# Reordering the TensorE step (projection, z, state projection, conv transposes, C transposes) around the shared PSUM banks, with the matching ScalarE and VectorE orders

A Trainium2 kernel in raw Bass, reviewed for correctness before it was run.

## The reference

~~~python
import numpy as np
import jax
import jax.numpy as jnp
def _softmax(x, axis=-1):
    return jax.nn.softmax(x, axis=axis)
def _gelu(x):
    return jax.nn.gelu(x, approximate=True)
def _silu(x):
    return jax.nn.silu(x)
def _sigmoid(x):
    return jax.nn.sigmoid(x)
def _layernorm(x, axis=-1, eps=1e-05):
    m = jnp.mean(x, axis=axis, keepdims=True)
    v = jnp.var(x, axis=axis, keepdims=True)
    return (x - m) / jnp.sqrt(v + eps)
def _scatter_add(tgt, idx, src, axis=0):
    return tgt.at[idx].add(src)
def _segment_sum(src, seg, n):
    return jax.ops.segment_sum(src, seg, n)
kernel_name = 'mk_seq_postln_d1_jaxref_r4_a4bc7a'
def setup_inputs(seed: int=0):
    np.random.seed(seed)
    _w = jnp.asarray
    def _L0_attn_setup():
        import jax, jax.numpy as jnp
        import numpy as np
        D_MODEL, D_STATE, D_CONV, D_INNER = (256, 16, 4, 512)
        BATCH, SEQ = (4, 512)
        def silu(v):
            return v * jax.nn.sigmoid(v)
        key = jax.random.key(seed)
        ks = jax.random.split(key, 7)
        x = jax.random.normal(ks[0], (BATCH, SEQ, D_MODEL), dtype=jnp.float32)
        s = 0.02
        W_in = jax.random.normal(ks[1], (D_MODEL, 2 * D_INNER), dtype=jnp.float32) * s
        conv_w = jax.random.normal(ks[2], (D_INNER, 1, D_CONV), dtype=jnp.float32) * s
        conv_b = jax.random.normal(ks[3], (D_INNER,), dtype=jnp.float32) * s
        W_xproj = jax.random.normal(ks[4], (D_INNER, 2 * D_STATE + 1), dtype=jnp.float32) * s
        A_log = jnp.log(jnp.tile(jnp.arange(1, D_STATE + 1, dtype=jnp.float32), (D_INNER, 1)))
        D = jnp.ones((D_INNER,), dtype=jnp.float32)
        W_out = jax.random.normal(ks[5], (D_INNER, D_MODEL), dtype=jnp.float32) * s
        return {'x': x, 'W_in': W_in, 'conv_w': conv_w, 'conv_b': conv_b, 'W_xproj': W_xproj, 'A_log': A_log, 'D': D, 'W_out': W_out}
    _L0_attn_in = _L0_attn_setup()
    def _L0_ffn_setup():
        import jax, jax.numpy as jnp
        import numpy as np
        BLOCK = 16
        _GRID = jnp.array([0.0, 0.5, 1.0, 1.5, 2.0, 3.0, 4.0, 6.0], dtype=jnp.float32)
        _MID = jnp.array([0.25, 0.75, 1.25, 1.75, 2.5, 3.5, 5.0], dtype=jnp.float32)
        def fp4_quant_dequant(x):
            shape = x.shape
            xb = x.reshape(shape[:-1] + (shape[-1] // BLOCK, BLOCK))
            scale = jnp.max(jnp.abs(xb), axis=-1, keepdims=True) / 6.0
            scale = jnp.maximum(scale, jnp.float32(1e-12))
            xn = xb / scale
            idx = jnp.searchsorted(_MID, jnp.abs(xn))
            q = _GRID[idx] * jnp.sign(xn) * scale
            return q.reshape(shape)
        def fp4_linear(x, w):
            xq = fp4_quant_dequant(x)
            wq = fp4_quant_dequant(w)
            return jnp.einsum('bsk,nk->bsn', xq, wq)
        key = jax.random.key(seed)
        k1, k2, k3, k4 = jax.random.split(key, 4)
        H, I = (256, 704)
        x = jax.random.normal(k1, (4, 1024, H), dtype=jnp.float32)
        w_gate = jax.random.normal(k2, (I, H), dtype=jnp.float32) * 0.02
        w_up = jax.random.normal(k3, (I, H), dtype=jnp.float32) * 0.02
        w_down = jax.random.normal(k4, (H, I), dtype=jnp.float32) * 0.02
        return {'x': x, 'w_gate': w_gate, 'w_up': w_up, 'w_down': w_down}
    _L0_ffn_in = _L0_ffn_setup()
    _d = {'L0_attn_x': _L0_attn_in['x'], 'L0_attn_W_in': _L0_attn_in['W_in'], 'L0_attn_conv_w': _L0_attn_in['conv_w'], 'L0_attn_conv_b': _L0_attn_in['conv_b'], 'L0_attn_W_xproj': _L0_attn_in['W_xproj'], 'L0_attn_A_log': _L0_attn_in['A_log'], 'L0_attn_D': _L0_attn_in['D'], 'L0_attn_W_out': _L0_attn_in['W_out'], 'L0_ffn_w_gate': _L0_ffn_in['w_gate'], 'L0_ffn_w_up': _L0_ffn_in['w_up'], 'L0_ffn_w_down': _L0_ffn_in['w_down']}
    _x0 = _d['L0_attn_x']
    _d['L0_attn_x'] = jax.random.normal(jax.random.fold_in(jax.random.key(seed), 1), (8, 2048, 256), dtype=_x0.dtype)
    del _x0
    return _d
def reference(L0_attn_x, L0_attn_W_in, L0_attn_conv_w, L0_attn_conv_b, L0_attn_W_xproj, L0_attn_A_log, L0_attn_D, L0_attn_W_out, L0_ffn_w_gate, L0_ffn_w_up, L0_ffn_w_down):
    def _L0_attn_ref(x, W_in, conv_w, conv_b, W_xproj, A_log, D, W_out):
        import jax, jax.numpy as jnp
        import numpy as np
        D_MODEL, D_STATE, D_CONV, D_INNER = (256, 16, 4, 512)
        BATCH, SEQ = (4, 512)
        def silu(v):
            return v * jax.nn.sigmoid(v)
        B, L, _ = x.shape
        xz = x @ W_in
        x_proj, z = jnp.split(xz, 2, axis=-1)
        xc = jax.lax.conv_general_dilated(x_proj.transpose(0, 2, 1), conv_w, window_strides=(1,), padding=[(D_CONV - 1, 0)], feature_group_count=D_INNER, dimension_numbers=('NCH', 'OIH', 'NCH'))
        x_conv = silu((xc + conv_b[None, :, None]).transpose(0, 2, 1))
        ssm = x_conv @ W_xproj
        delta = jax.nn.softplus(ssm[..., 0])
        Bm = ssm[..., 1:1 + D_STATE]
        Cm = ssm[..., 1 + D_STATE:]
        deltaB = delta[..., None] * Bm
        h_mean = jnp.einsum('bld,bln->bdn', x_conv, deltaB) / L
        y = jnp.einsum('bdn,bln->bld', h_mean, Cm)
        y = y + D[None, None, :] * x_conv
        y = y * silu(z)
        return y @ W_out
    def _L0_ffn_ref(x, w_gate, w_up, w_down):
        import jax, jax.numpy as jnp
        import numpy as np
        BLOCK = 16
        _GRID = jnp.array([0.0, 0.5, 1.0, 1.5, 2.0, 3.0, 4.0, 6.0], dtype=jnp.float32)
        _MID = jnp.array([0.25, 0.75, 1.25, 1.75, 2.5, 3.5, 5.0], dtype=jnp.float32)
        def fp4_quant_dequant(x):
            shape = x.shape
            xb = x.reshape(shape[:-1] + (shape[-1] // BLOCK, BLOCK))
            scale = jnp.max(jnp.abs(xb), axis=-1, keepdims=True) / 6.0
            scale = jnp.maximum(scale, jnp.float32(1e-12))
            xn = xb / scale
            idx = jnp.searchsorted(_MID, jnp.abs(xn))
            q = _GRID[idx] * jnp.sign(xn) * scale
            return q.reshape(shape)
        def fp4_linear(x, w):
            xq = fp4_quant_dequant(x)
            wq = fp4_quant_dequant(w)
            return jnp.einsum('bsk,nk->bsn', xq, wq)
        gate = fp4_linear(x, w_gate)
        y = fp4_linear(x, w_up)
        h = jax.nn.silu(gate) * y
        return fp4_linear(h, w_down)
    x = L0_attn_x
    x = _layernorm(x + _L0_attn_ref(x, L0_attn_W_in, L0_attn_conv_w, L0_attn_conv_b, L0_attn_W_xproj, L0_attn_A_log, L0_attn_D, L0_attn_W_out), axis=-1)
    x = _layernorm(x + _L0_ffn_ref(x, L0_ffn_w_gate, L0_ffn_w_up, L0_ffn_w_down), axis=-1)
    return x
_drawn_inputs = setup_inputs
def setup_inputs(seed=0):
    import zlib
    import numpy as np
    out = dict(_drawn_inputs(seed))
    spreads = {'L0_attn_D': (1.0, 0.6)}
    factors = {'L0_attn_W_in': 8.0,
     'L0_attn_conv_w': 8.0,
     'L0_attn_conv_b': 8.0,
     'L0_attn_W_xproj': 8.0,
     'L0_attn_W_out': 8.0}
    for name, (base, spread) in spreads.items():
        noise = np.random.default_rng([zlib.crc32(name.encode()), seed]).standard_normal(out[name].shape)
        drawn = base * np.exp(spread * noise) if base else spread * noise
        out[name] = jnp.asarray(drawn.astype(out[name].dtype))
    for name, factor in factors.items():
        out[name] = (out[name] * factor).astype(out[name].dtype)
    return out
~~~

## The kernel before

This version passed the check below.

Parts that the change does not touch are left out, as marked.

~~~python
from contextlib import ExitStack
import concourse.bass as bass
from concourse import mybir
ALU = mybir.AluOpType
ACT = mybir.ActivationFunctionType
AX_X = mybir.AxisListType.X
F32 = mybir.dt.float32
F32R = mybir.dt.float32r
BF16 = mybir.dt.bfloat16
I32 = mybir.dt.int32
P = 128
TPS = 4
ST = TPS * P
EPS = 1e-5
QB = 16
TWO22 = 4194304.0
TIE = 1.0 - 2.0 ** -24
HALF_STEP = 1.5 * TWO22
NO_SIGN = 0x7FFFFFFF
def at_least(eng, sem, value):
    if isinstance(value, int) and value <= 0:
        return
    eng.wait_ge(sem, value)
def capped(value, top):
    return min(value, top) if isinstance(value, int) else value
def block_kernel(nc, x, W_in, conv_w, conv_b, W_xproj, D_skip, W_out, w_gate, w_up, w_down, out):
    B, L, DM = x.shape
    DI = W_in.shape[1] // 2
    NS = (W_xproj.shape[1] - 1) // 2
    NX = W_xproj.shape[1]
    KC = conv_w.shape[2]
    FF = w_gate.shape[0]
    KM = DM // P
    NB = DI // P
    SPS = L // ST
    NSUP = B * SPS
    NT = NSUP * TPS
    FC = FF // P
    FR = FF - FC * P
    H3 = 3 * NS
    QX = DM // QB
    QH = FF // QB
# ... lines 43 to 46 left out
    with ExitStack() as ctx:
        def sb(name, shape, dt=F32):
            return ctx.enter_context(nc.sbuf_tensor(name, shape, dt))
        def sem(name):
            return ctx.enter_context(nc.semaphore(name))
# ... lines 52 to 106 left out
        pgu = ctx.enter_context(nc.psum_tensor("pgu", [P, 3 * 512], F32))
        pa = ctx.enter_context(nc.psum_tensor("pa", [P, 512], F32))
        pb = ctx.enter_context(nc.psum_tensor("pb", [P, 512], F32))
        pc = ctx.enter_context(nc.psum_tensor("pc", [P, 512], F32))
        pd = ctx.enter_context(nc.psum_tensor("pd", [P, 512], F32))
        pe_ = ctx.enter_context(nc.psum_tensor("pe_", [P, 512], F32))
# ... lines 113 to 187 left out
        NWEIGHTS = 11
        flat_sz = szr[:, :, :, :].rearrange("p a b c -> p (a b c)")
        flat_xc = xcr[:, :, :, :].rearrange("p a b c -> p (a b c)")
        GW = (FC + 1) * DM
# ... lines 192 to 218 left out
        def wait_apart(eng, *waits):
            waits = [(sm, v if isinstance(v, int) else eng.to_reg(v)) for sm, v in waits
                     if not (isinstance(v, int) and v <= 0)]
            eng.wait_ge(id_ready, 2)
            for sm, v in waits:
                eng.wait_ge(sm, v)
        def exists(number, top=NT):
            return not isinstance(number, int) or 0 <= number < top
        def ring_place(s, j):
            if j > 0:
                return j - 1, s
            return NB - 1, ((s + SPS - 1) % SPS if isinstance(s, int) else s - 1)
        def late_y(j, s):
            return j == 0 and isinstance(s, int) and s == 0
        def tail_here(j, s, sg):
            return exists(sg - 1, NSUP) and j == (0 if late_y(0, s) else 1)
        block = ctx.enter_context(nc.Block())
        @block.sync
        def _(q):
            q.dma_start(raw_in.rearrange("p (k n) -> p k n", k=KM),
                        W_in.rearrange("(k p) n -> p k n", p=P)).then_inc(w_landed, 16)
            for raw, w in ((raw_g, w_gate), (raw_u, w_up)):
                v = raw.rearrange("p (c k) -> p c k", c=FC + 1)
                q.dma_start(v[:, 0:FC, :], w[0:FC * P, :].rearrange("(c p) k -> p c k", p=P))\
                    .then_inc(w_landed, 16)
                q.dma_start(v[0:FR, FC, :], w[FC * P:FF, :]).then_inc(w_landed, 16)
            q.dma_start(raw_d.rearrange("p (m k) -> p m k", m=KM),
                        w_down.rearrange("(m p) k -> p m k", p=P)).then_inc(w_landed, 16)
            q.dma_start(wout[:, :, :], W_out.rearrange("(c p) n -> p c n", p=P)).then_inc(w_landed, 16)
            q.dma_start(wxp[:, :, :], W_xproj.rearrange("(c p) n -> p c n", p=P)).then_inc(w_landed, 16)
            q.dma_start(cw[:, :, :], conv_w.rearrange("(c p) a k -> p c (a k)", p=P)).then_inc(w_landed, 16)
            with nc.allow_non_contiguous_dma(reason="512 values, once"):
# ... lines 251 to 253 left out
            def body(i, sg, b, s):
                for j in range(TPS):
# ... lines 256 to 264 left out
                    if exists(v):
                        jb, sb_ = ring_place(s, j)
                        wait_apart(q, (xc_ready, v + 1), (yd_done, w))
                        q.dma_start(xcr[:, jb, sb_, :], xcs[:, jb % 2, :]).then_inc(xc_saved[jb % 2], 16)
                    if exists(tz):
                        q.wait_ge(out_ready, tz + 1)
                        q.dma_start(of[tz], outb[:, j % 2, :]).then_inc(out_saved[j % 2], 16)
            walk(body, q.Fori, last=2)
            for k in range(2):
                q.wait_ge(out_saved[k], 16 * (NT // 2))
        @block.gpsimd
        def _(pool):
            pool.memset(ident[:, :], 0.0).then_inc(id_zero, 1)
            pool.wait_ge(id_zero, 1)
            pool.affine_select(out=ident[:, :], in_=ident[:, :], compare_op=ALU.not_equal, fill=1.0,
# ... lines 280 to 286 left out
            def gate(i, j, s, w):
                pool.wait_ge(yd_done, w + 1)
                pool.wait_ge(z_ready, w + 1)
                pool.tensor_tensor(g[:, s % 2, j, :], g[:, s % 2, j, :], szr[:, j, s, :], ALU.mult)\
                    .then_inc(g_ready, 1)
            def body(i, sg, b, s):
                for j in range(TPS):
# ... lines 294 to 303 left out
                    if j == 0 and exists(v):
                        st = sg - 1
                        wait_apart(pool, (ssm_added, 4 * st + 4), (ct_pe, st))
                        c_in = ssm[:, :, 1 + NS:NX]
                        c2 = ccat[:, :, :].rearrange("p t (a n) -> p t a n", a=3)
# ... lines 309 to 313 left out
                    if exists(to):
                        wait_apart(pool, (mv1_done, to + 1), (r1_ready, to))
                        pool.tensor_scalar(rs1[:, :], mv1[:, 1:2], EPS, None, ALU.add).then_inc(rs1_eps, 1)
                        pool.wait_ge(rs1_eps, to + 1)
                        pool.tensor_tensor(rs1[:, :], rs1[:, :], nhalf[:, :], ALU.pow).then_inc(rs1_done, 1)
                        wait_apart(pool, (rs1_done, to + 1))
                        pool.tensor_scalar(nm1[:, :], mv1[:, 0:1], rs1[:, :], -1.0, ALU.mult, ALU.mult)\
                            .then_inc(nm1_done, 1)
                    if p1:
                        wait_apart(pool, (conv, 3 * u))
                        if isinstance(s, int) and s == 0:
                            pool.memset(xps[:, 0:KC - 1], 0.0).then_inc(hist_set, 1)
                        else:
                            pool.tensor_copy(xps[:, 0:KC - 1], hist[:, j, :]).then_inc(hist_set, 1)
                        wait_apart(pool, (hist_set, u + 1), (xp_copied, u + 1), (xc_ready, u))
                        pool.tensor_copy(hist[:, j, :], xps[:, ST:ST + KC - 1])
                        pool.tensor_scalar(acc[:, :], xps[:, KC - 1:KC - 1 + ST], cw[:, j, KC - 1:KC],
                                           cb[:, j:j + 1], ALU.mult, ALU.add).then_inc(tap_done, 1)
                    if exists(tg):
                        pool.wait_ge(hq_link, 6 * tg + 6)
                        pool.tensor_tensor(blocks(hbuf[:, FF:2 * FF]), blocks(hnq[:, :]),
                                           spread(qsh[:, 1, :]), ALU.mult).then_inc(hprod_done, 1)
                    if exists(td):
# ... lines 337 to 341 left out
                        pool.tensor_scalar(nm2[:, :], mv2[:, 0:1], rs2[:, :], -1.0, ALU.mult, ALU.mult)\
                            .then_inc(nm2_done, 1)
                    if p2 and late_y(j, s):
                        gate(i, j, s, w)
            walk(body, pool.Fori)
        def weight_groups():
            groups = []
            for n, base in ((0, 0), (1, FF)):
                for k in range(KM):
                    rows = [(c, P if c < FC else FR) for c in range(FC + 1)]
                    for part in (rows[0:4], rows[4:]):
                        pieces = [(quant_w[n][0:m, c * DM + k * P:c * DM + (k + 1) * P], m)
                                  for c, m in part]
                        width = sum(m for _, m in part)
                        lo = base + part[0][0] * P
                        groups.append((P, pieces, wgu_hi[:, k, lo:lo + width], wgu_lo[:, k, lo:lo + width]))
            for c in range(FC + 1):
                m = P if c < FC else FR
                pieces = [(quant_w[2][:, h * FF + c * P:h * FF + c * P + m], P) for h in range(KM)]
                groups.append((m, pieces, wd_hi[0:m, c, :], wd_lo[0:m, c, :]))
            return groups
        W_GROUPS = weight_groups()
        W_NEEDS = [1] * 4 + [2] * 4 + [3] * (FC + 1)
        @block.tensor
        def _(pe):
            pe.wait_ge(id_ready, 2)
            for n, (rows, pieces, _, _) in enumerate(W_GROUPS):
                bank = (pa, pb)[n % 2]
                pe.wait_ge(wq_ready, W_NEEDS[n])
                at_least(pe, wt_lo, n - 1)
                at = 0
                for src, m in pieces:
                    mm = pe.transpose(bank[0:rows, at:at + m], src, ident[0:src.shape[0], 0:src.shape[0]])
                    at += m
                mm.then_inc(wt_pe, 1)
            pe.wait_ge(wt_lo, len(W_GROUPS))
            pe.wait_ge(win_l, 1)
            pe.wait_ge(w_landed, 16 * NWEIGHTS)
            def split_product(bank, n, pairs):
                for m, (lhsT, rhs) in enumerate(pairs):
                    mm = pe.matmul(bank, lhsT, rhs, start=(m == 0), stop=(m == len(pairs) - 1))
                return mm
            def y_product(j, s, b, i, w, ssm_before):
                wait_apart(pe, (h_ready, b + 1), (ct_ready, i + 1), (yd_done, w), (ssm_added, ssm_before))
                pe.matmul(pc[:, :], hcat[:, j * P:(j + 1) * P], ctr[:, s, :], start=True, stop=True)\
                    .then_inc(y_pe, 1)
            def projection(bank, cols):
                return split_product(bank, ST, [(win_hi[:, k, cols], xt_hi[:, k, :]) for k in range(KM)]
                                     + [(win_hi[:, k, cols], xt_lo[:, k, :]) for k in range(KM)]
                                     + [(win_lo[:, k, cols], xt_hi[:, k, :]) for k in range(KM)])
            def z_product(j, s, u, sg):
                at_least(pe, z_ready, u)
                if j == 0:
                    pe.wait_ge(xt_l, 2 * sg + 2)
                projection(pb[:, :], slice(DI + j * P, DI + (j + 1) * P)).then_inc(z_pe, 1)
            def partial_state(sg, y_before, xp_before, xct_before):
                pe.wait_ge(dB_ready, sg)
                pe.wait_ge(xct_copied, 4 * sg)
                pe.wait_ge(ssm_added, 4 * sg)
                at_least(pe, yd_done, y_before)
                for t in range(TPS):
                    mm = pe.matmul(pc[0:H3, :], dB[:, t, :], xct[:, t, :],
                                   start=(t == 0), stop=(t == TPS - 1))
                mm.then_inc(h_pe, 1)
                wait_apart(pe, (cc_ready, sg), (xp_copied, xp_before), (xct_copied, xct_before))
                for t in range(TPS):
                    mm = pe.transpose(pa[0:H3, t * P:(t + 1) * P], ccat[:, t, :], ident[:, :])
                mm.then_inc(ct_pe, 1)
            def output_projection(i, j, s, to, td):
                pe.wait_ge(g_ready, 4 * i)
                at_least(pe, hqT_hi, 2 * td + 2)
                at_least(pe, hqT_lo, 2 * td + 2)
                at_least(pe, r_done, to)
                for c in range(NB):
                    mm = pe.matmul(pd[:, 0:DM], g[:, (s + 1) % 2, c, j * P:(j + 1) * P],
                                   wout[:, c, :], start=(c == 0), stop=(c == NB - 1))
                mm.then_inc(o_pe, 1)
            def transposed_x(td, tx):
                pe.wait_ge(xprod_done, tx + 1)
                at_least(pe, hqT_hi, 2 * td + 1)
                at_least(pe, hqT_lo, 2 * td + 1)
                at_least(pe, xqT_lo, tx)
                for c in range(KM):
                    mm = pe.transpose(pe_[:, c * P:(c + 1) * P], xqs[:, c * P:(c + 1) * P], ident[:, :])
                mm.then_inc(xq_pe, 1)
            def body(i, sg, b, s):
                for j in range(TPS):
                    u, w = 4 * sg + j, 4 * i + j
                    v, to, tx, tg, td, tz = u - 1, w - 4, w - 5, w - 6, w - 7, w - 8
                    p1, p2 = exists(sg, NSUP), exists(i, NSUP)
                    jb = (j - 1) % NB
                    if j == 0 and p1:
                        pe.wait_ge(xin_landed, 16 * (sg + 1))
                        at_least(pe, xp_copied, u)
                        at_least(pe, z_ready, u)
                        for k in range(KM):
                            for t in range(TPS):
                                mm = pe.transpose((pa, pb)[k][:, t * P:(t + 1) * P],
                                                  xin[:, t, k * P:(k + 1) * P], ident[:, :])
                            mm.then_inc(xt_pe, 1)
                    if p2 and not late_y(j, s):
                        y_product(j, s, b, i, w, capped(v, NT))
                    if exists(tg):
                        pe.wait_ge(xqT_hi, tg + 1)
                        pe.wait_ge(xqT_lo, tg + 1)
                        at_least(pe, h_done, tg)
                        for lo in range(0, 2 * FF, 512):
                            hi_ = min(lo + 512, 2 * FF)
                            pairs = [(xqT[:, k, :], wgu_hi[:, k, lo:hi_]) for k in range(KM)] \
                                + [(xqT[:, k, :], wgu_lo[:, k, lo:hi_]) for k in range(KM)] \
                                + [(xqT[:, KM + k, :], wgu_hi[:, k, lo:hi_]) for k in range(KM)]
                            mm = split_product(pgu[:, lo:hi_], hi_ - lo, pairs)
                        mm.then_inc(gu_pe, 1)
                    if exists(td):
                        pe.wait_ge(hprod_done, td + 1)
                        at_least(pe, xqT_hi, capped(tx, NT))
                        at_least(pe, xqT_lo, capped(tx, NT))
                        for n in range(4):
                            mm = pe.transpose(pe_[:, n * P:(n + 1) * P],
                                              hbuf[:, FF + n * P:FF + (n + 1) * P], ident[:, :])
                        mm.then_inc(hq_pe, 1)
                        at_least(pe, r_done, capped(to, NT))
                        at_least(pe, r2_done, td)
                        for n in range(4, FC + 1):
                            mm = pe.transpose(pd[:, (n - 4) * P:(n - 3) * P],
                                              hbuf[:, FF + n * P:FF + (n + 1) * P], ident[:, :])
                        mm.then_inc(hq_pe, 1)
                    if not late_y(j, s) and p1:
                        z_product(j, s, u, sg)
                    if j == 1 and exists(to):
                        output_projection(i, j, s, to, td)
                    if j == 1 and exists(tx):
                        transposed_x(td, tx)
                    if j == 1 and tail_here(j, s, sg):
                        partial_state(sg, w + 1, u, v)
                    if exists(v):
                        pe.wait_ge(xc_ready, v + 1)
                        if j == 1:
                            at_least(pe, ct_ready, sg)
                        pe.wait_ge(xp_copied, v + 1)
                        if j == 0 and p1:
                            pe.wait_ge(xt_l, 2 * sg + 1)
                        for t in range(TPS):
                            mm = pe.transpose(pa[:, t * P:(t + 1) * P], xcs[:, jb % 2, t * P:(t + 1) * P],
                                              ident[:, :])
                        mm.then_inc(xct_pe, 1)
                        at_least(pe, yd_done, w if late_y(j, s) else w + 1)
                        at_least(pe, ssm_added, v)
                        if j == 1:
                            at_least(pe, h_added, sg)
                        for t in range(TPS):
                            mm = pe.matmul(pc[:, t * NX:(t + 1) * NX], xcs[:, jb % 2, t * P:(t + 1) * P],
                                           wxp[:, jb, :], start=True, stop=True)
                        mm.then_inc(ssm_pe, 1)
                    if j != 1 and exists(tx):
                        transposed_x(td, tx)
                    if j != 1 and exists(to):
                        output_projection(i, j, s, to, td)
                    if p1:
                        if j == 0:
                            pe.wait_ge(xt_l, 2 * sg + 2)
                        at_least(pe, xct_copied, u)
                        projection(pa[:, :], slice(j * P, (j + 1) * P)).then_inc(xp_pe, 1)
                    if exists(td):
                        pe.wait_ge(hqT_hi, 2 * td + 2)
                        pe.wait_ge(hqT_lo, 2 * td + 2)
                        pe.wait_ge(r_done, capped(to + 1, NT))
                        pairs = []
                        for c in range(FC + 1):
                            m_ = P if c < FC else FR
                            pairs += [(hqT[0:m_, c, :], wd_hi[0:m_, c, :]),
                                      (hqT[0:m_, c, :], wd_lo[0:m_, c, :]),
                                      (hqT[0:m_, FC + 1 + c, :], wd_hi[0:m_, c, :])]
                        split_product(pd[:, 0:DM], DM, pairs).then_inc(dn_pe, 1)
                    if j == 0 and tail_here(j, s, sg):
                        partial_state(sg, w, u + 1 if p1 else u, u)
                    if p2 and late_y(j, s):
                        y_product(j, s, b, i, w, u)
                    if late_y(j, s) and p1:
                        z_product(j, s, u, sg)
            walk(body, pe.Fori)
        @block.scalar
        def _(act):
            act.wait_ge(w_landed, 16 * NWEIGHTS)
            act.activation(win_hi[:, :, :].rearrange("p k n -> p (k n)"), raw_in, ACT.Copy).then_inc(win_h, 1)
            for n, (rows, pieces, hi, _) in enumerate(W_GROUPS):
                act.wait_ge(wt_pe, n + 1)
                act.activation(hi, (pa, pb)[n % 2][0:rows, 0:hi.shape[1]], ACT.Copy).then_inc(wt_hi, 1)
            def silu_table():
                act.activation(warm[:, :], ident[:, 0:1], ACT.Silu)
            def silu_z(i, j, s, u, w):
                act.wait_ge(z_pe, u + 1)
                if exists(i, NSUP):
                    act.wait_ge(g_ready, w + 1)
                act.activation(szr[:, j, s, :], pb[:, :], ACT.Silu).then_inc(z_ready, 1)
            def xc_copy(j, jb, v):
                act.wait_ge(xct_pe, v + 1)
                act.activation(xct[:, :, jb * P:(jb + 1) * P],
                               pa[:, :].rearrange("p (t n) -> p t n", t=TPS), ACT.Copy)\
                    .then_inc(xct_copied, 1)
            def c_copy(j, s, sg):
                act.wait_ge(ct_pe, sg)
                act.activation(ctr[:, ring_place(s, 0)[1], :], pa[0:H3, :], ACT.Copy).then_inc(ct_ready, 1)
            def softplus(sg):
                st = sg - 1
                act.wait_ge(ssm_added, 4 * st + 4)
                at_least(act, d_ready, st)
                act.activation(sp[:, 0, :], ssm[:, :, 0], ACT.Abs).then_inc(sp_link, 1)
# ... lines 550 to 553 left out
            def body(i, sg, b, s):
                for j in range(TPS):
                    u, w = 4 * sg + j, 4 * i + j
                    v, to, tx, tg, td, tz = u - 1, w - 4, w - 5, w - 6, w - 7, w - 8
                    p1 = exists(sg, NSUP)
                    jb = (j - 1) % NB
                    if j == 0 and p1:
                        for k in range(KM):
                            act.wait_ge(xt_pe, 2 * sg + k + 1)
                            act.activation(xt_hi[:, k, :], (pa, pb)[k][:, :], ACT.Copy).then_inc(xt_h, 1)
                    if exists(td):
                        act.wait_ge(hq_pe, 2 * td + 1)
                        act.activation(hqT[:, 0:4, :], pe_[:, :].rearrange("p (c n) -> p c n", c=4), ACT.Copy)\
                            .then_inc(hqT_hi, 1)
                        act.wait_ge(hq_pe, 2 * td + 2)
                        act.activation(hqT[:, 4:6, :], pd[:, 0:2 * P].rearrange("p (c n) -> p c n", c=2),
                                       ACT.Copy).then_inc(hqT_hi, 1)
                    if exists(tg):
                        act.wait_ge(gu_pe, tg + 1)
                        at_least(act, hq_link, 6 * tg)
                        act.activation(hbuf[:, 0:FF], pgu[:, 0:FF], ACT.Silu).then_inc(sg_ready, 1)
                    if exists(tx):
                        act.wait_ge(xq_link, 6 * tx + 4)
                        act.activation(xbig[:, :], xv[:, :], ACT.Abs, scale=TWO22).then_inc(xbig_ready, 1)
                    if exists(v):
                        act.wait_ge(conv, 3 * v + 3)
                        at_least(act, ssm_pe, v - 1)
                        at_least(act, xc_saved[jb % 2], 16 * (2 * (sg - (1 if j == 0 else 0)) + jb // 2))
                        act.activation(xcs[:, jb % 2, :], acc[:, :], ACT.Silu).then_inc(xc_ready, 1)
                    if exists(tz):
                        act.wait_ge(nm2_done, tz + 1)
                        at_least(act, out_saved[j % 2], 16 * (2 * i + j // 2 - 4))
                        act.activation(outb[:, j % 2, :], r2[:, :], ACT.Identity, bias=nm2[:, :],
                                       scale=rs2[:, :]).then_inc(out_ready, 1)
                    if j != 1 and exists(v):
                        xc_copy(j, jb, v)
                    if exists(tx):
                        act.wait_ge(xq_pe, tx + 1)
                        act.activation(xqT[:, 0:KM, :], pe_[:, 0:DM].rearrange("p (c n) -> p c n", c=KM), ACT.Copy)\
                            .then_inc(xqT_hi, 1)
                    if j == 0 and exists(v) and late_y(j, s):
                        softplus(sg)
                    if not late_y(j, s) and p1:
                        silu_z(i, j, s, u, w)
                    if exists(tg):
                        act.wait_ge(hq_link, 6 * tg + 4)
                        act.activation(hbuf[:, 0:FF], hbuf[:, FF:2 * FF], ACT.Abs, scale=TWO22)\
                            .then_inc(hbig_ready, 1)
                    if j == 1 and tail_here(j, s, sg):
                        c_copy(j, s, sg)
                    if j == 1 and exists(v):
                        xc_copy(j, jb, v)
                    if p1:
                        act.wait_ge(xp_pe, u + 1)
                        at_least(act, conv, 3 * u)
                        at_least(act, tap_done, u)
                        act.activation(xps[:, KC - 1:KC - 1 + ST], pa[:, :], ACT.Copy).then_inc(xp_copied, 1)
                    if j == 0 and tail_here(j, s, sg):
                        c_copy(j, s, sg)
                    if late_y(j, s) and p1:
                        silu_z(i, j, s, u, w)
                    if exists(to):
                        act.wait_ge(nm1_done, to + 1)
                        act.activation(r1[:, j, :], r1[:, j, :], ACT.Identity, bias=nm1[:, :], scale=rs1[:, :])\
                            .then_inc(r1_ready, 1)
                    if j == 0 and exists(v) and not late_y(j, s):
                        softplus(sg)
                        silu_table()
            walk(body, act.Fori)
        @block.vector
        def _(dve):
            def q_absmax(src, small):
                return dve.tensor_reduce(small[0], blocks(src), AX_X, ALU.max, apply_absolute_value=True)
            def q_scale(small):
                return dve.tensor_scalar(small[1], small[0], 1.0 / 6.0, 1e-12, ALU.mult, ALU.max)
# ... lines 629 to 635 left out
            def q_take(v, big, q):
                return dve.scalar_tensor_tensor(q, big, HALF_STEP, v, ALU.max, ALU.subtract)
            dve.memset(raw_g[FR:P, FC * DM:GW], 0.0)
            dve.memset(raw_u[FR:P, FC * DM:GW], 0.0).then_inc(w_zero, 1)
            dve.memset(hacc[:, :], 0.0).then_inc(w_zero, 1)
            dve.memset(hbuf[:, 2 * FF:FF + (FC + 1) * P], 0.0).then_inc(w_zero, 1)
            dve.wait_ge(w_landed, 16 * NWEIGHTS)
            dve.wait_ge(w_zero, 3)
# ... lines 644 to 662 left out
            for n, (rows, pieces, hi, lo) in enumerate(W_GROUPS):
                dve.wait_ge(wt_hi, n + 1)
                dve.tensor_tensor(lo, (pa, pb)[n % 2][0:rows, 0:lo.shape[1]], hi, ALU.subtract)\
                    .then_inc(wt_lo, 1)
            small_x = [qsx[:, r, :] for r in range(3)]
            small_h = [qsh[:, r, :] for r in range(3)]
            def y_skip(i, j, s, w):
# ... lines 670 to 672 left out
                dve.scalar_tensor_tensor(g[:, s % 2, j, :], xcr[:, j, s, :], dsk[:, j:j + 1], pc[:, :],
                                         ALU.mult, ALU.add).then_inc(yd_done, 1)
            def delta_b(sg):
                st = sg - 1
# ... lines 677 to 686 left out
            def add_state(sg, s, b):
                st = sg - 1
                dve.wait_ge(h_pe, st + 1)
                at_least(dve, h_added, st)
                dve.tensor_tensor(hacc[:, :], hacc[:, :], pc[0:H3, :], ALU.add).then_inc(h_added, 1)
                if isinstance(s, int) and s == 0:
                    dve.wait_ge(h_added, st + 1)
                    dve.tensor_scalar(hcat[:, :], hacc[:, :], 1.0 / L, None, ALU.mult)\
                        .then_inc(h_link, 1)
# ... lines 696 to 701 left out
                    dve.wait_ge(h_ready, b + 1)
            def add_projection(j, v, sg):
                dve.wait_ge(ssm_pe, v + 1)
                view = pc[:, 0:TPS * NX].rearrange("p (t n) -> p t n", t=TPS)
                if j == 1:
                    at_least(dve, dB_ready, sg)
                    at_least(dve, cc_ready, sg)
                    dve.tensor_copy(ssm[:, :, :], view).then_inc(ssm_added, 1)
                else:
                    dve.wait_ge(ssm_added, v)
                    dve.tensor_tensor(ssm[:, :, :], ssm[:, :, :], view, ALU.add).then_inc(ssm_added, 1)
            def body(i, sg, b, s):
                for j in range(TPS):
# ... lines 715 to 719 left out
                    def tap(k):
                        if not exists(v):
                            return
                        if k == 0:
                            dve.wait_ge(tap_done, v + 1)
                        else:
                            dve.wait_ge(conv, 3 * v + k)
                        dve.scalar_tensor_tensor(acc[:, :], xps[:, k:k + ST], cw[:, jb, k:k + 1], acc[:, :],
                                                 ALU.mult, ALU.add).then_inc(conv, 1)
                    if j == 0 and p1:
                        for k in range(KM):
                            dve.wait_ge(xt_h, 2 * sg + k + 1)
                            dve.tensor_tensor(xt_lo[:, k, :], (pa, pb)[k][:, :], xt_hi[:, k, :],
                                              ALU.subtract).then_inc(xt_l, 1)
                    if p2 and not late_y(j, s):
                        y_skip(i, j, s, w)
# ... lines 736 to 750 left out
                    if exists(td):
                        dve.wait_ge(hqT_hi, 2 * td + 1)
                        dve.tensor_tensor(hqT[:, FC + 1:FC + 5, :], pe_[:, :].rearrange("p (c n) -> p c n", c=4),
                                          hqT[:, 0:4, :], ALU.subtract).then_inc(hqT_lo, 1)
                        dve.wait_ge(hqT_hi, 2 * td + 2)
                        dve.tensor_tensor(hqT[:, FC + 5:FC + 7, :],
                                          pd[:, 0:2 * P].rearrange("p (c n) -> p c n", c=2),
                                          hqT[:, 4:6, :], ALU.subtract).then_inc(hqT_lo, 1)
                    if exists(tx):
                        dve.wait_ge(xbig_ready, tx + 1)
                        q_add(xv[:, :], xbig[:, :]).then_inc(xq_link, 1)
                        dve.wait_ge(xq_link, 6 * tx + 5)
                        q_take(xv[:, :], xbig[:, :], xnq[:, :]).then_inc(xq_link, 1)
                    if j == 1 and tail_here(j, s, sg):
                        delta_b(sg)
                    if exists(tg):
# ... lines 767 to 769 left out
                    if j != 1 and exists(v):
                        add_projection(j, v, sg)
                    if exists(tg):
                        dve.wait_ge(h_done, tg + 1)
                        q_absmax(h, small_h).then_inc(hq_link, 1)
                    if exists(to):
                        dve.wait_ge(o_pe, to + 1)
                        dve.wait_ge(xres_landed[j % 2], 16 * (2 * i + j // 2 - 1))
                        dve.tensor_tensor(r1[:, j, :], pd[:, 0:DM], xres[:, j % 2, :], ALU.add)\
                            .then_inc(r_done, 1)
                    if exists(tg):
                        at_least(dve, hprod_done, tg)
                        dve.wait_ge(hq_link, 6 * tg + 1)
                        q_scale(small_h).then_inc(hq_link, 1)
                    if exists(to):
                        wait_apart(dve, (r_done, to + 1))
                        dve.bn_stats(st1[:, :], r1[:, j, :]).then_inc(st1_done, 1)
                    if exists(tg):
                        dve.wait_ge(hq_link, 6 * tg + 2)
                        q_inverse(small_h).then_inc(hq_link, 1)
                    if exists(to):
                        wait_apart(dve, (st1_done, to + 1), (r1_ready, to))
                        dve.bn_aggr(mv1[:, :], st1[:, :]).then_inc(mv1_done, 1)
                    if exists(tg):
                        dve.wait_ge(hq_link, 6 * tg + 3)
                        q_divide(h, small_h, h).then_inc(hq_link, 1)
                    if exists(tx):
                        dve.wait_ge(xqT_hi, tx + 1)
                        dve.tensor_tensor(xqT[:, KM:2 * KM, :], pe_[:, 0:DM].rearrange("p (c n) -> p c n", c=KM),
                                          xqT[:, 0:KM, :], ALU.subtract).then_inc(xqT_lo, 1)
                    if exists(tg):
                        dve.wait_ge(hbig_ready, tg + 1)
                        q_add(h, hbuf[:, 0:FF]).then_inc(hq_link, 1)
                        dve.wait_ge(hq_link, 6 * tg + 5)
                        q_take(h, hbuf[:, 0:FF], hnq[:, :]).then_inc(hq_link, 1)
                    if j == 1 and tail_here(j, s, sg):
                        add_state(sg, s, b)
                    if j == 1 and exists(v):
                        add_projection(j, v, sg)
                    if j == 0 and tail_here(j, s, sg):
                        delta_b(sg)
                    if exists(td):
                        dve.wait_ge(dn_pe, td + 1)
                        at_least(dve, out_ready, td)
                        dve.tensor_tensor(r2[:, :], pd[:, 0:DM], r1[:, (j - 3) % TPS, :], ALU.add)\
                            .then_inc(r2_done, 1)
                        dve.wait_ge(r2_done, td + 1)
                        dve.bn_stats(st2[:, :], r2[:, :]).then_inc(st2_done, 1)
                        wait_apart(dve, (st2_done, td + 1))
                        dve.bn_aggr(mv2[:, :], st2[:, :]).then_inc(mv2_done, 1)
                    if j == 0 and tail_here(j, s, sg):
                        add_state(sg, s, b)
                    if p2 and late_y(j, s):
                        y_skip(i, j, s, w)
            walk(body, dve.Fori)
_INS = ['L0_attn_x', 'L0_attn_W_in', 'L0_attn_conv_w', 'L0_attn_conv_b', 'L0_attn_W_xproj', 'L0_attn_D',
        'L0_attn_W_out', 'L0_ffn_w_gate', 'L0_ffn_w_up', 'L0_ffn_w_down']
def kernel(**inputs):
    import numpy as _np
    import concourse.bacc as _bacc
    from concourse import mybir as _mybir
    from concourse.bass_utils import run_bass_kernel_spmd as _run
    nc = _bacc.Bacc("TRN2", target_bir_lowering=False, num_devices=1)
    arrays, args = {}, []
    for name in _INS:
        a = _np.ascontiguousarray(inputs[name])
        arrays[f"in_{name}_dram"] = a
        args.append(nc.dram_tensor(f"in_{name}_dram", a.shape, _mybir.dt.from_np(a.dtype), kind="ExternalInput").ap())
    shape = inputs['L0_attn_x'].shape
    args.append(nc.dram_tensor("out_0_dram", shape, _mybir.dt.float32, kind="ExternalOutput").ap())
# ... lines 840 to 843 left out
~~~

## The change

The change issues the input projection earlier in each pipeline step, so that ScalarE can copy `xps` sooner and the conv taps of the next step start earlier. `partial_state` is split into the state matmul and `transposed_c`, and the conv transposes, the state projection and the down projection become helpers that can be placed separately. In each step bank `pa` now carries the projection first and the conv transposes after it, and the waits on `xp_copied`, `xct_copied` and `ct_ready` are rearranged to suit. ScalarE and VectorE take their work in the corresponding new order.

~~~diff
--- before.py
+++ after.py
@@ -393,17 +393,18 @@
                 at_least(pe, z_ready, u)
                 if j == 0:
                     pe.wait_ge(xt_l, 2 * sg + 2)
                 projection(pb[:, :], slice(DI + j * P, DI + (j + 1) * P)).then_inc(z_pe, 1)
-            def partial_state(sg, y_before, xp_before, xct_before):
+            def partial_state(sg, y_before):
                 pe.wait_ge(dB_ready, sg)
                 pe.wait_ge(xct_copied, 4 * sg)
                 pe.wait_ge(ssm_added, 4 * sg)
                 at_least(pe, yd_done, y_before)
                 for t in range(TPS):
                     mm = pe.matmul(pc[0:H3, :], dB[:, t, :], xct[:, t, :],
                                    start=(t == 0), stop=(t == TPS - 1))
                 mm.then_inc(h_pe, 1)
+            def transposed_c(sg, xp_before, xct_before):
                 wait_apart(pe, (cc_ready, sg), (xp_copied, xp_before), (xct_copied, xct_before))
                 for t in range(TPS):
                     mm = pe.transpose(pa[0:H3, t * P:(t + 1) * P], ccat[:, t, :], ident[:, :])
                 mm.then_inc(ct_pe, 1)
@@ -423,17 +424,48 @@
                 at_least(pe, xqT_lo, tx)
                 for c in range(KM):
                     mm = pe.transpose(pe_[:, c * P:(c + 1) * P], xqs[:, c * P:(c + 1) * P], ident[:, :])
                 mm.then_inc(xq_pe, 1)
+            def transposed_conv(j, jb, sg, u, v, p1):
+                pe.wait_ge(xc_ready, v + 1)
+                if p1:
+                    pe.wait_ge(xp_copied, u + 1)
+                if j == 1:
+                    at_least(pe, ct_ready, sg)
+                for t in range(TPS):
+                    mm = pe.transpose(pa[:, t * P:(t + 1) * P], xcs[:, jb % 2, t * P:(t + 1) * P],
+                                      ident[:, :])
+                mm.then_inc(xct_pe, 1)
+            def state_projection(j, jb, s, sg, v, w):
+                pe.wait_ge(xc_ready, v + 1)
+                at_least(pe, yd_done, w if late_y(j, s) else w + 1)
+                at_least(pe, ssm_added, v)
+                if j == 1:
+                    at_least(pe, h_added, sg)
+                for t in range(TPS):
+                    mm = pe.matmul(pc[:, t * NX:(t + 1) * NX], xcs[:, jb % 2, t * P:(t + 1) * P],
+                                   wxp[:, jb, :], start=True, stop=True)
+                mm.then_inc(ssm_pe, 1)
+            def down_projection(to, td):
+                pe.wait_ge(hqT_hi, 2 * td + 2)
+                pe.wait_ge(hqT_lo, 2 * td + 2)
+                pe.wait_ge(r_done, capped(to + 1, NT))
+                pairs = []
+                for c in range(FC + 1):
+                    m_ = P if c < FC else FR
+                    pairs += [(hqT[0:m_, c, :], wd_hi[0:m_, c, :]),
+                              (hqT[0:m_, c, :], wd_lo[0:m_, c, :]),
+                              (hqT[0:m_, FC + 1 + c, :], wd_hi[0:m_, c, :])]
+                split_product(pd[:, 0:DM], DM, pairs).then_inc(dn_pe, 1)
             def body(i, sg, b, s):
                 for j in range(TPS):
                     u, w = 4 * sg + j, 4 * i + j
                     v, to, tx, tg, td, tz = u - 1, w - 4, w - 5, w - 6, w - 7, w - 8
                     p1, p2 = exists(sg, NSUP), exists(i, NSUP)
                     jb = (j - 1) % NB
                     if j == 0 and p1:
                         pe.wait_ge(xin_landed, 16 * (sg + 1))
-                        at_least(pe, xp_copied, u)
+                        at_least(pe, xct_copied, v)
                         at_least(pe, z_ready, u)
                         for k in range(KM):
                             for t in range(TPS):
                                 mm = pe.transpose((pa, pb)[k][:, t * P:(t + 1) * P],
@@ -465,57 +497,35 @@
                         for n in range(4, FC + 1):
                             mm = pe.transpose(pd[:, (n - 4) * P:(n - 3) * P],
                                               hbuf[:, FF + n * P:FF + (n + 1) * P], ident[:, :])
                         mm.then_inc(hq_pe, 1)
-                    if not late_y(j, s) and p1:
-                        z_product(j, s, u, sg)
-                    if j == 1 and exists(to):
-                        output_projection(i, j, s, to, td)
-                    if j == 1 and exists(tx):
-                        transposed_x(td, tx)
-                    if j == 1 and tail_here(j, s, sg):
-                        partial_state(sg, w + 1, u, v)
-                    if exists(v):
-                        pe.wait_ge(xc_ready, v + 1)
-                        if j == 1:
-                            at_least(pe, ct_ready, sg)
-                        pe.wait_ge(xp_copied, v + 1)
-                        if j == 0 and p1:
-                            pe.wait_ge(xt_l, 2 * sg + 1)
-                        for t in range(TPS):
-                            mm = pe.transpose(pa[:, t * P:(t + 1) * P], xcs[:, jb % 2, t * P:(t + 1) * P],
-                                              ident[:, :])
-                        mm.then_inc(xct_pe, 1)
-                        at_least(pe, yd_done, w if late_y(j, s) else w + 1)
-                        at_least(pe, ssm_added, v)
-                        if j == 1:
-                            at_least(pe, h_added, sg)
-                        for t in range(TPS):
-                            mm = pe.matmul(pc[:, t * NX:(t + 1) * NX], xcs[:, jb % 2, t * P:(t + 1) * P],
-                                           wxp[:, jb, :], start=True, stop=True)
-                        mm.then_inc(ssm_pe, 1)
-                    if j != 1 and exists(tx):
-                        transposed_x(td, tx)
-                    if j != 1 and exists(to):
-                        output_projection(i, j, s, to, td)
                     if p1:
                         if j == 0:
                             pe.wait_ge(xt_l, 2 * sg + 2)
-                        at_least(pe, xct_copied, u)
+                        at_least(pe, xct_copied, v)
                         projection(pa[:, :], slice(j * P, (j + 1) * P)).then_inc(xp_pe, 1)
+                    if not late_y(j, s) and p1:
+                        z_product(j, s, u, sg)
+                    if j != 1 and exists(v):
+                        state_projection(j, jb, s, sg, v, w)
+                    if exists(tx):
+                        transposed_x(td, tx)
+                    if exists(to):
+                        output_projection(i, j, s, to, td)
+                    if j == 1 and tail_here(j, s, sg):
+                        partial_state(sg, w + 1)
+                    if j != 1 and exists(v):
+                        transposed_conv(j, jb, sg, u, v, p1)
                     if exists(td):
-                        pe.wait_ge(hqT_hi, 2 * td + 2)
-                        pe.wait_ge(hqT_lo, 2 * td + 2)
-                        pe.wait_ge(r_done, capped(to + 1, NT))
-                        pairs = []
-                        for c in range(FC + 1):
-                            m_ = P if c < FC else FR
-                            pairs += [(hqT[0:m_, c, :], wd_hi[0:m_, c, :]),
-                                      (hqT[0:m_, c, :], wd_lo[0:m_, c, :]),
-                                      (hqT[0:m_, FC + 1 + c, :], wd_hi[0:m_, c, :])]
-                        split_product(pd[:, 0:DM], DM, pairs).then_inc(dn_pe, 1)
+                        down_projection(to, td)
+                    if j == 1 and tail_here(j, s, sg):
+                        transposed_c(sg, u + 1, v)
+                    if j == 1 and exists(v):
+                        transposed_conv(j, jb, sg, u, v, p1)
+                        state_projection(j, jb, s, sg, v, w)
                     if j == 0 and tail_here(j, s, sg):
-                        partial_state(sg, w, u + 1 if p1 else u, u)
+                        partial_state(sg, w)
+                        transposed_c(sg, u + 1 if p1 else u, u)
                     if p2 and late_y(j, s):
                         y_product(j, s, b, i, w, u)
                     if late_y(j, s) and p1:
                         z_product(j, s, u, sg)
@@ -579,36 +589,36 @@
                         act.wait_ge(conv, 3 * v + 3)
                         at_least(act, ssm_pe, v - 1)
                         at_least(act, xc_saved[jb % 2], 16 * (2 * (sg - (1 if j == 0 else 0)) + jb // 2))
                         act.activation(xcs[:, jb % 2, :], acc[:, :], ACT.Silu).then_inc(xc_ready, 1)
+                    if p1:
+                        act.wait_ge(xp_pe, u + 1)
+                        at_least(act, conv, 3 * u)
+                        at_least(act, tap_done, u)
+                        act.activation(xps[:, KC - 1:KC - 1 + ST], pa[:, :], ACT.Copy).then_inc(xp_copied, 1)
+                    if not late_y(j, s) and p1:
+                        silu_z(i, j, s, u, w)
+                    if exists(tx):
+                        act.wait_ge(xq_pe, tx + 1)
+                        act.activation(xqT[:, 0:KM, :], pe_[:, 0:DM].rearrange("p (c n) -> p c n", c=KM), ACT.Copy)\
+                            .then_inc(xqT_hi, 1)
                     if exists(tz):
                         act.wait_ge(nm2_done, tz + 1)
                         at_least(act, out_saved[j % 2], 16 * (2 * i + j // 2 - 4))
                         act.activation(outb[:, j % 2, :], r2[:, :], ACT.Identity, bias=nm2[:, :],
                                        scale=rs2[:, :]).then_inc(out_ready, 1)
                     if j != 1 and exists(v):
                         xc_copy(j, jb, v)
-                    if exists(tx):
-                        act.wait_ge(xq_pe, tx + 1)
-                        act.activation(xqT[:, 0:KM, :], pe_[:, 0:DM].rearrange("p (c n) -> p c n", c=KM), ACT.Copy)\
-                            .then_inc(xqT_hi, 1)
                     if j == 0 and exists(v) and late_y(j, s):
                         softplus(sg)
-                    if not late_y(j, s) and p1:
-                        silu_z(i, j, s, u, w)
                     if exists(tg):
                         act.wait_ge(hq_link, 6 * tg + 4)
                         act.activation(hbuf[:, 0:FF], hbuf[:, FF:2 * FF], ACT.Abs, scale=TWO22)\
                             .then_inc(hbig_ready, 1)
                     if j == 1 and tail_here(j, s, sg):
                         c_copy(j, s, sg)
                     if j == 1 and exists(v):
                         xc_copy(j, jb, v)
-                    if p1:
-                        act.wait_ge(xp_pe, u + 1)
-                        at_least(act, conv, 3 * u)
-                        at_least(act, tap_done, u)
-                        act.activation(xps[:, KC - 1:KC - 1 + ST], pa[:, :], ACT.Copy).then_inc(xp_copied, 1)
                     if j == 0 and tail_here(j, s, sg):
                         c_copy(j, s, sg)
                     if late_y(j, s) and p1:
                         silu_z(i, j, s, u, w)
@@ -803,10 +813,8 @@
                         dve.wait_ge(hq_link, 6 * tg + 5)
                         q_take(h, hbuf[:, 0:FF], hnq[:, :]).then_inc(hq_link, 1)
                     if j == 1 and tail_here(j, s, sg):
                         add_state(sg, s, b)
-                    if j == 1 and exists(v):
-                        add_projection(j, v, sg)
                     if j == 0 and tail_here(j, s, sg):
                         delta_b(sg)
                     if exists(td):
                         dve.wait_ge(dn_pe, td + 1)
@@ -816,8 +824,10 @@
                         dve.wait_ge(r2_done, td + 1)
                         dve.bn_stats(st2[:, :], r2[:, :]).then_inc(st2_done, 1)
                         wait_apart(dve, (st2_done, td + 1))
                         dve.bn_aggr(mv2[:, :], st2[:, :]).then_inc(mv2_done, 1)
+                    if j == 1 and exists(v):
+                        add_projection(j, v, sg)
                     if j == 0 and tail_here(j, s, sg):
                         add_state(sg, s, b)
                     if p2 and late_y(j, s):
                         y_skip(i, j, s, w)
~~~

## The check

The check is the build for the chip, then a run in the instruction-level simulator with its race detector on. The run must end, and the outputs must be finite and agree with the reference within bounds. The ways it can end:

A. it passes
B. a data race: two accesses to the same memory (SBUF, PSUM or DRAM) that nothing orders, a PSUM bank conflict among them
C. a semaphore race: a wait that different increments can meet, or an increment or clear that is not ordered with a wait and can change what the wait sees
D. deadlock or hang: instructions wait on each other for ever, whether the build finds the cycle, the simulator stops, or the run times out
E. NaN or inf turns up in an output or on the way
F. wrong values: finite, but they differ from the reference by more than the check allows
G. a read of memory that was never written or still holds another tile's data, or an access out of bounds
H. the build refuses the kernel: no space, an operand or instruction that the hardware rules do not allow, or a check of the builder such as low-precision accumulation
I. the chip stops the program with an error

## The review, before the run

Numbers used: SPS = 4, NSUP = 32, NT = 128. `ring_place`, `late_y` and the wait on `h_ready, b + 1` imply sg = i + 4.

**Bank `pa`, ordinary step.** The order is now projection(u), then the conv transposes of v = u-1.
- The conv transposes wait `xp_copied, u + 1`, so the projection has been read.
- The next projection waits `xct_copied, v`, so the transposes of the step before have been read.
- At j = 0 the x transposes wait `xct_copied, v`, and the projection then waits `xt_l, 2 * sg + 2`. Safe.

**Bank `pa`, ordinary tail (j = 1, s not 0).** `transposed_c(sg, u + 1, v)` follows the projection and waits `xp_copied, u + 1`. `transposed_conv` then waits `ct_ready, sg`. Safe.

**Bank `pa`, late tail (s = 0, j = 0).** This is the doubtful place.
- The last writer of `pa` in this step is `transposed_c(sg, u + 1 if p1 else u, u)`. Its reader is ScalarE's `c_copy`, which reads `pa[0:H3, :]` and raises `ct_ready` to sg.
- The next writer is now the j = 1 projection, which waits only `at_least(pe, xct_copied, v)`. With u' = u+1 this asks for `xct_copied` >= u. ScalarE reaches that count in `xc_copy` at j = 0, before softplus, `hbig` and `c_copy` in its own order.
- The wait on `ct_ready, sg` survives only in `transposed_conv`, after the projection has already overwritten the bank. Previously the conv transposes were the first `pa` write at j = 1, so that wait protected it.

Indirect orders for that pair, all TensorE waits between the two writes:
- `y_product` waits `ct_ready, i + 1`. At sg = 4, i = 0 that is 1, while the copy in question makes it 4.
- `h_ready` and `yd_done` come from VectorE, which needs `h_pe` and `y_pe`, not `c_copy`.
- The late `z_product` waits `z_ready, u`, which is the previous step's SiLU. The j = 1 `z_product` waits u+1, which would imply `c_copy`, but it now comes after the projection.
- `hprod_done` leads back to `hbig_ready`, the ScalarE instruction just before `c_copy`. `xqT_hi` and the VectorE counters lead back no later.
- At the first instance (i = 0, w = 1) the tg, td, to and tx work does not exist, so even those are absent.

ScalarE's read of `pa` and TensorE's next write are therefore unordered at sg = 4, 8, ..., 28. At sg = 32 there is no projection. In time the copy probably finishes first, because TensorE waits for the state chain, so the values may well be right. A race detector needs an order, not luck. The Trainium skill's PSUM page also asks for semaphore protection per bank and quadrant.

**Bank `pb`.** The x transposes and `z_product` wait `z_ready, u`, and at j = 0 `xt_l`. Safe.

**Bank `pc`.** The y product, state projection and partial state are separated by `yd_done`, `ssm_added` and `h_added`. At j = 1 `add_state` still precedes `add_projection`. Safe.

**Banks `pd`, `pe_`.** The waits on `hqT_hi`, `hqT_lo`, `r_done`, `r2_done` and `xqT_*` are unchanged. Safe.

**`xcs` reuse.** `ssm_pe, v - 1` no longer implies that the transposes of v-2 are done, since the state projection goes first. ScalarE itself waited `xct_pe` for v-2 in its earlier `xc_copy`. Safe.

**`xps`, `acc`, `hist`.** The earlier copy still waits `conv, 3 * u` and `tap_done, u`. Safe.

**`xct`.** `partial_state` precedes the j = 1 transposes on TensorE, and `xc_copy` waits for those. Safe.

**Drain, sg = 32, p1 false.** The transposes of block 127 wait `xc_ready, 128`, which follows ScalarE's copy of block 126. Safe.

**Deadlock.** At j = 1 `dn_pe` precedes `ssm_pe` on TensorE, and VectorE takes r2 before `add_projection`. In the late step softplus, `delta_b`, `partial_state`, `h_ready`, y, gate and z SiLU form a chain with no cycle. Nonlate `silu_z` needs `z_product` and gate(w), which needs y_skip(w). The lines left out for GpSimd are the one uncertainty.

**Counts, shapes, numerics.** Each semaphore keeps its increments per item from the same engine. Operands and accumulation flags are unchanged.

Least trust: the j = 1 projection into `pa` directly after a late tail.

A 0.13, B 0.78, C 0.02, D 0.04, E 0.005, F 0.015, G 0.005, H 0.003, I 0.002.
Forecast: B

## The result

The version failed with a data race.

~~~text
PsumBankConflict: PSUM bank conflict (core 0): Activation READ(pa) and the earlier PE WRITE(pa) both use PSUM bank 3, partitions 0-31, and nothing orders them: the earlier instruction is PE instruction #62 and engine Activation is only synchronized with PE instructions through #50. Two engines may not access one 2048-byte PSUM bank within the same 32-partition quadrant at the same time, reads included and whether or not their bytes overlap (here partitions 0-127 on PE and 0-127 on Activation): the bank is one single-ported RAM per partition and the hardware does not arbitrate. On trn2 the NEFF runs to completion and NRT reports TRAINIUM_NC_ERROR_TYPE_PSUM_COLLISION (NRT_EXEC_COMPLETED_WITH_ERR, code 1004), a colliding read can return corrupted data and a colliding Activation or DVE write is mostly dropped; measured for every pairing of a PE write, an Activation read or write and a DVE read or write in one block, clean across quadrants and across banks. Order the two with a semaphore wait, or put them on different banks. (neuron-cc's scheduler fences such pairs, in a pass concourse does not run; Tile serializes the accesses to each PSUM bank.)
Prior Instruction I-3066 :  PE Matmult out=[dt.float32@pa_set:[[512, 128], [1, 512]]] in=[dt.float32r@xt_hi_set+512:[[1024, 128], [1, 512]], dt.float32r@win_lo_set+1152:[[2048, 128], [1, 128]]] start_tensor_calc=False stop_tensor_calc=True tile_size=(128, 128) tile_position=(0, 0)  update:S[xp_pe]++1
Current Instruction I-8387 : ACT Activation wait:S[xp_pe]>=1 out=[dt.float32@xps_set+3:[[515, 128], [1, 512]]] in=[dt.float32@pa_set:[[512, 128], [1, 512]], 0, 1, 0] func=ActivationFunctionType.Copy  update:S[xp_copied]++1
~~~

## The repair

A later version passed the same check. Against the failing version:

~~~diff
--- before.py
+++ after.py
@@ -496,18 +496,21 @@
                         at_least(pe, r2_done, td)
                         for n in range(4, FC + 1):
                             mm = pe.transpose(pd[:, (n - 4) * P:(n - 3) * P],
                                               hbuf[:, FF + n * P:FF + (n + 1) * P], ident[:, :])
                         mm.then_inc(hq_pe, 1)
                     if p1:
                         if j == 0:
                             pe.wait_ge(xt_l, 2 * sg + 2)
                         at_least(pe, xct_copied, v)
+                        at_least(pe, xp_copied, u)
+                        if j == 1 and late_y(0, s):
+                            at_least(pe, ct_ready, sg)
                         projection(pa[:, :], slice(j * P, (j + 1) * P)).then_inc(xp_pe, 1)
                     if not late_y(j, s) and p1:
                         z_product(j, s, u, sg)
                     if j != 1 and exists(v):
                         state_projection(j, jb, s, sg, v, w)
                     if exists(tx):
                         transposed_x(td, tx)
                     if exists(to):
                         output_projection(i, j, s, to, td)
~~~

## Why

**Which instructions collided.** The later one is ScalarE's copy out of `pa` into `xps`, waiting `S[xp_pe]>=1`. In `act.wait_ge(xp_pe, u + 1)` that means u = 0. The earlier one is a matmul into `pa` with stationary operand `win_lo_set+1152`. The rows of `win_lo` are 1024 wide, so 1152 is k = 1, column 128. That is the last matmul of `projection(pa[:, :], slice(j * P, (j + 1) * P))` at j = 1, hence u = 1 of sg = 0. TensorE was allowed to write block 1's projection into the bank with no proof that block 0's had been read.

**The instruction numbers agree.** If only transposes and matmuls are counted, the weight groups give 4 × 6 + 6 × 2 = 36. The x transposes add 8 (44), projection(0) adds 6 (#45 to #50), z(0) adds 6 (#51 to #56), and projection(1) is #57 to #62. ScalarE's wait reaches exactly #50, and the conflict is with #62.

**Why nothing orders them.** Between the two projections TensorE has these waits on ScalarE or VectorE:
- `at_least(pe, xct_copied, v)` in front of projection(1). Here v = 0, and `at_least` drops a value of zero or less.
- `at_least(pe, z_ready, u)` in z(0), with u = 0, dropped as well.
- `xt_l, 2`, which TensorE had already met before projection(0).

From u = 2 on the chain orders each projection after the `xps` copy of the block before. `xct_copied >= u - 1` covers the conv transposes issued in step u-1, and these waited `xp_copied, u`. In step 0, v = -1, so `transposed_conv` does not exist and the chain has no first link.

The old kernel ran the conv transposes of block u-1 before projection(u). They waited `xp_copied, v + 1`, and the projection then waited `xct_copied, u`. At u = 1 that gave `xp_copied >= 1` and `xct_copied >= 1`. Moving the projection ahead and lowering the wait to v removed this for u = 1.

**The repair.** `at_least(pe, xp_copied, u)` before the projection removes the reported fault. At u = 1 it waits for `xp_copied >= 1`, which the racing ScalarE copy itself raises on completion. This is a real order, so it cures the race. For u >= 2 it repeats what the transposes already give.

`if j == 1 and late_y(0, s):` with `at_least(pe, ct_ready, sg)` has no part in this message: at sg = 0 the value is zero and is dropped. By the code it closes a second gap. After a late tail (s = 0, sg > 0), `transposed_c` writes `pa`, `c_copy` reads it, and no printed wait ordered the j = 1 projection after that read. The new `xp_copied` wait would not cover it, since ScalarE issues the `xps` copy before `c_copy` in that step.

**Not settled.** The message shown reports one conflict, so no run shows the second gap alone, and none has only one of the two additions. The message does not say whether the accesses overlapped in simulated time, nor whether any value was wrong.

## On a chip

Yes, it could do harm: the Trainium skill's page "PSUM — Partial Sum Buffer" says that a TensorE write and a ScalarE read meeting in one bank and quadrant end the run with an error status and mostly give the reader wrong data, and a projection that finished first would put block 1's data into block 0's `xps`. In the code only the six matmuls of z(0) stand between the two, so ScalarE's single copy may finish in time, but nothing makes it; no chip run is shown.

## The review in hindsight

The forecast letter was right, and so were the bank and the line: the j = 1 projection into `pa`, guarded only by `at_least(pe, xct_copied, v)`. The trip and the read were not the reported ones. The review placed the race at sg = 4, 8, ..., 28 against `c_copy`; the tool reported sg = 0, u = 1 against the `xps` copy. The repair's `ct_ready` wait fits the gap the review described, but no run shows that gap on its own.

The reported race was passed over under "Bank `pa`, ordinary step": "The next projection waits `xct_copied, v`, so the transposes of the step before have been read." That assumes a step before that issued transposes, and a wait value above zero. At u = 1, v is 0 and `if isinstance(value, int) and value <= 0:` discards the wait, while `exists(v)` with v = -1 leaves step 0 without `transposed_conv`. Putting u = 0 and u = 1 into the general argument would have shown that no TensorE wait on `xp_copied` precedes projection(1). The review worked the drain at sg = 32 with numbers, but not the first two steps.

## What to carry to other kernels

When a buffer's release is proved through an intermediate user (projection read, then transposes, then the next projection), check the first trips, where that user may not exist and a wait on a count of zero is dropped. If a change moves a writer ahead of the instruction that carried the wait, list every reader that wait protected and give the new first writer its own wait on each. A direct wait on the reader's completion count does not depend on the intermediate user having run; check its value on the first trips too.
